# A change to a kernel

A Trainium2 kernel in Tile. Each change is traced through the code before it is run; then its result is given, and at the end why.

## The inputs

From the reference program:

~~~python
kernel_name = 'mk_recurrent_d1_jaxref_r4_78e0d2'
~~~

The reference program's inputs, by name, type and shape:

~~~text
L0_attn_x: float32 [8, 512, 512]
L0_attn_Wq: float32 [512, 512]
L0_attn_Wk: float32 [512, 512]
L0_attn_Wv: float32 [512, 512]
L0_attn_Wo: float32 [512, 512]
L0_attn_Wg1: float32 [512, 32]
L0_attn_Wg2: float32 [32, 512]
L0_attn_norm_weight: float32 [512]
L0_ffn_gate_w: float32 [16, 512]
L0_ffn_Wg: float32 [16, 512, 128]
L0_ffn_Wu: float32 [16, 512, 128]
L0_ffn_Wd: float32 [16, 128, 512]
L0_ffn_sWg: float32 [512, 128]
L0_ffn_sWu: float32 [512, 128]
L0_ffn_sWd: float32 [128, 512]
L0_ffn_shared_gate_w: float32 [512, 1]
~~~

## The kernel

This version passes the check below. Parts that the changes do not touch are left out, as marked.

~~~python
from contextlib import ExitStack, contextmanager, nullcontext
import numpy as np
import concourse.bass as bass
import concourse.tile as tile
from concourse import mybir
from concourse._compat import with_exitstack
from concourse.ap import dram_disjoint_views
F32 = mybir.dt.float32
F16 = mybir.dt.float16
I32 = mybir.dt.int32
U32 = mybir.dt.uint32
AF = mybir.ActivationFunctionType
ALU = mybir.AluOpType
AX = mybir.AxisListType
P = 128
B, N, D = 8, 512, 512
H, HD = 16, 32
G, HG = 4, 4
C = 128
NC = N // C
NT = B * NC
KC = D // P
E, F, TOPK = 16, 128, 4
EA = E + 1
RK = HD
Q = 32
LN_EPS, RMS_EPS = 1e-5, 1e-6
BASE = 10000.0
NB = (B * N * TOPK + E * (P - 1)) // P
WE = KC * 2 * F + D
TMP = 4
FIRST = 2
NBQ = -(-NB // 4)
QUAD = 4
GROUP = 16
SWAP = [(i + HD // 2) % HD for i in range(HD)]
def shape_constants():
# ... lines 38 to 44 left out
    dq = np.exp(lam[:, None] * (i[None, :] + f(1.0)))
    c["dq"] = np.repeat(dq.reshape(G, HG, 1, C), HD, axis=2).reshape(G, P, C).transpose(1, 0, 2)
    c["dk"] = np.exp(lam[None, :] * (f(C) - f(1.0) - i[:, None]))
    lc = np.exp(lam * f(C))
    c["lamc"] = np.repeat(lc.reshape(G, HG, 1), HD, axis=2).reshape(G, P).T
    half = HD // 2
    theta = (f(BASE) ** (f(-2.0) * np.arange(half, dtype=f) / f(HD))).astype(f)
    ang = (np.arange(N, dtype=f)[None, :] * theta[:, None]).astype(f)
    c["cos"] = np.tile(np.cos(ang), (2 * HG, 1))
    c["sin"] = np.tile(np.concatenate([-np.sin(ang), np.sin(ang)], axis=0), (HG, 1))
    c["ident"] = np.eye(P)
    sel = np.zeros((P, H - HG + Q))
    exp = np.zeros((H, G, P))
# ... lines 58 to 62 left out
    c["four"] = np.tile(np.eye(Q), (P // Q, P // Q))
    c["fold"] = np.tile(np.eye(Q)[:, :EA], (P // Q, 1))
    c["tri"] = np.triu(np.ones((P, P)), 1)
    c["iota_e"] = np.tile(np.arange(E), (P, 1))
    c["reset"] = np.tile((np.arange(NT) > 0)[None], (P, E)).reshape(P, E * NT)
    out = {k: np.ascontiguousarray(v.reshape(P, -1), dtype=f) for k, v in c.items()}
    out["exp"] = exp.reshape(H, D).astype(f)
    out["iota_b"] = (np.arange(P, dtype=f)[:, None] // Q * NBQ + np.arange(NBQ, dtype=f)).astype(f)
    out["whole"] = np.tile(np.arange(NB), (P, 1)).astype(np.float16)
    out["token"] = (
        np.arange(NT)[None, :] * P + np.arange(P)[:, None] - B * N // 2).astype(np.float16)
    return out
@with_exitstack
def tile_block(ctx: ExitStack, tc: tile.TileContext, a: dict, out: bass.AP):
    nc = tc.nc
    PSUM = bass.MemoryType.PSUM
    x = a["x"]
    dram = ctx.enter_context(tc.tile_pool(name="dram", bufs=1, space=bass.MemoryType.DRAM))
    const = ctx.enter_context(tc.tile_pool(name="const", bufs=1))
    pp = ctx.enter_context(tc.tile_pool(name="pp", bufs=1, space=PSUM))
    def bank(tag, name):
        return pp.tile([P, 512], F32, tag=tag, name=name, bufs={"a": 4, "k": 1, "m": 1, "d": 2}[tag])
    xn_d = dram.tile([B * N, D + E], F32, name="xn_d", tag="xn_d")
    xT_d = [dram.tile([P, KC * N], F32, name=f"xT_d{b}", tag=f"xT_d{b}") for b in range(B)]
    sh_d = [dram.tile([N, D], F32, name=f"sh_d{b}", tag=f"sh_d{b}") for b in range(B)]
    s_d = [dram.tile([N, D], F32, name=f"s_d{b}", tag=f"s_d{b}") for b in range(FIRST)]
    y_d = dram.tile([NB * P, D], F32, name="y_d", tag="y_d")
    def load(pool, name, shape, dt=F32):
        t = pool.tile(shape, dt, tag=name, name=name, bufs=1)
        flat = t if len(shape) == 2 else t.rearrange(
            "p a b -> p (a b)" if len(shape) == 3 else "p a b c -> p (a b c)")
        nc.sync.dma_start(flat, a[name])
        return t
    def load_w(pool, name):
        t = pool.tile([P, KC, D], F32, tag=name, name=name, bufs=1)
        nc.sync.dma_start(t, a[name].rearrange("(k p) n -> p k n", p=P))
        return t
    root = const.tile([P, 1], F32, tag="root", name="root")
    nc.vector.memset(root, -0.5)
    eps_rms = const.tile([P, 1], F32, tag="eps_rms", name="eps_rms")
    nc.vector.memset(eps_rms, RMS_EPS)
# ... lines 104 to 107 left out
    att = ctx.enter_context(tc.tile_pool(name="att", bufs=1, side="left"))
    scr1 = left.enter_context(tc.tile_pool(name="scr1", bufs=1, side="left"))
    p1 = right.enter_context(tc.tile_pool(name="p1", bufs=1, side="right"))
    xs_of = {}
    def load_x(b):
        t = p1.tile([P, NC, D], F32, tag="x", name=f"x_{b}", bufs=3)
        rows = x[b].rearrange("(t p) d -> p t d", p=P)
        for ts in [slice(i, i + 1) for i in range(NC)] if b == 0 else [slice(0, NC)]:
            nc.sync.dma_start(t[:, ts, :], rows[:, ts, :])
        xs_of[b] = t
    load_x(0)
    ident = load(const, "ident", [P, P])
    rt_w = load(p1, "rt_w", [P, KC, Q])
    fold = load(p1, "fold", [P, EA])
    load_x(1)
    sw = p1.tile([P, WE], F32, tag="sw", name="sw", bufs=1)
    nc.sync.dma_start(sw, a["experts"][:, E, :])
    iota_e = load(p1, "iota_e", [P, E])
    tri = load(p1, "tri", [P, P])
    reset = load(p1, "reset", [P, E * NT])
    token = load(const, "token", [P, NT], F16)
    whole = load(const, "whole", [P, NB], F16)
    iota_b = load(p1, "iota_b", [P, NBQ])
    ones = p1.tile([P, P], F32, tag="ones", name="ones")
    nc.vector.memset(ones, 1.0)
    load_x(2)
    wv = load_w(const, "wv")
    wg1 = load(const, "wg1", [P, KC, Q])
    wg2 = load(const, "wg2", [P, P])
    four = load(const, "four", [P, P])
# ... lines 138 to 149 left out
    w4 = p1.tile([P, NT, TOPK], F32, tag="w4", name="w4")
    posi = const.tile([P, TOPK, NT], I32, tag="posi", name="posi")
    sp = const.tile([P, 2, TOPK * NT], F16, tag="slot", name="sp")
    eoff = const.tile([P, 2, NBQ], I32, tag="eoff", name="eoff")
    def of_block(what, i):
        return eoff[i // NBQ * Q : i // NBQ * Q + 1, what, i % NBQ : i % NBQ + 1]
    idx = p1.tile([P, TOPK, NT], F32, tag="idx", name="idx")
    last_pe = []
    @contextmanager
    def on_pe():
        with tc.issue_after(last_pe[-1]) if last_pe else nullcontext():
            yield
        traced = nc.cur_bb.bb.instructions
        last_pe.append(next(
            i for i in reversed(traced) if i.engine == mybir.EngineType.PE))
    def behind(engine):
        last = next(
            (i for i in reversed(nc.cur_bb.bb.instructions) if i.engine == engine), None)
        return tc.issue_after(last) if last else nullcontext()
    POOL, DVE, ACT = (
        mybir.EngineType.Pool, mybir.EngineType.DVE, mybir.EngineType.Activation)
    xT_of, xT1_of, plT_of, lg_of, h1_of, sg_of = ({} for _ in range(6))
    oh = p1.tile([P, TOPK, E, NT], F32, tag="oh", name="oh")
    mask = p1.tile([P, E, NT], F32, tag="mask", name="mask")
    def norm(b):
        xs = xs_of[b]
        mv = p1.tile([P, NC, 2], F32, tag="mv", name=f"mv_{b}", bufs=2)
        rstd = p1.tile([P, NC], F32, tag="rstd", name=f"rstd_{b}", bufs=2)
        tiles = [slice(t, t + 1) for t in range(NC)] if b == 0 else [slice(0, NC)]
        def stand(engine):
            return behind(engine) if b < 2 else nullcontext()
        def center(ts):
            for t in range(ts.start, ts.stop):
                with stand(DVE):
                    nc.vector.tensor_scalar(
                        xs[:, t, :], xs[:, t, :], mv[:, t, 0:1], rstd[:, t : t + 1],
                        ALU.subtract, ALU.mult)
        for i, ts in enumerate(tiles):
            for t in range(ts.start, ts.stop):
                st = p1.tile([P, 6], F32, tag="st", name=f"st_{b}_{t}", bufs=4)
                with stand(DVE):
                    nc.vector.bn_stats(st, xs[:, t, :])
                with stand(DVE):
                    nc.vector.bn_aggr(mv[:, t, :], st)
            with stand(POOL):
                nc.gpsimd.tensor_scalar(rstd[:, ts], mv[:, ts, 1], LN_EPS, None, ALU.add)
            with stand(POOL):
                nc.gpsimd.tensor_tensor(
                    rstd[:, ts], rstd[:, ts],
                    root.to_broadcast([P, ts.stop - ts.start]), ALU.pow)
            if i:
                center(tiles[i - 1])
        center(tiles[-1])
        nc.sync.dma_start(
            xn_d[b * N : (b + 1) * N, :D].rearrange("(t p) d -> p t d", p=P), xs)
    def turn(b):
        xs = xs_of.pop(b)
        if b:
            xT = p1.tile([P, KC, N], F32, tag="xT1", name=f"xT1_{b}", bufs=2)
        else:
            xT = xT_of[b] = att.tile([P, KC, N], F32, tag="xT", name=f"xT_{b}", bufs=1)
        xT1_of[b] = xT
        for t in range(NC):
            ps = bank("a", f"psT_{b}_{t}")
            with on_pe():
                for k in range(KC):
                    nc.tensor.transpose(
                        ps[:, k * P : (k + 1) * P], xs[:, t, k * P : (k + 1) * P], ident)
            nc.scalar.copy(
                xT[:, :, t * P : (t + 1) * P], ps.rearrange("p (k n) -> p k n", n=P))
        if b:
            nc.sync.dma_start(xT_d[b], xT.rearrange("p k n -> p (k n)"))
    def route_1(b):
        plT = bank("a", f"plT_{b}")
        with on_pe():
            for k in range(KC):
                nc.tensor.matmul(
                    plT[k * Q : (k + 1) * Q, :], lhsT=rt_w[:, k, :], rhs=xT1_of[b][:, k, :],
                    start=True, stop=True)
        lT = p1.tile([P, N], F32, tag="lT", name=f"lT_{b}", bufs=1)
        nc.vector.tensor_copy(lT, plT)
        plT_of[b] = lT
    def route_2(b):
        lT = plT_of.pop(b)
        pl = bank("a", f"pl_{b}")
        with on_pe():
            for t in range(NC):
                nc.tensor.matmul(
                    pl[:, t * EA : (t + 1) * EA], lhsT=lT[:, t * P : (t + 1) * P], rhs=fold,
                    start=True, stop=True)
        lg = p1.tile([P, NC, EA], F32, tag="lg", name=f"lg_{b}", bufs=2)
        nc.vector.tensor_copy(lg.rearrange("p t e -> p (t e)"), pl[:, : NC * EA])
        sg = p1.tile([P, NC], F32, tag="sg", name=f"sg_{b}", bufs=2)
        nc.scalar.activation(sg, lg[:, :, E], AF.Sigmoid)
        sg_of[b] = sg
        mx = p1.tile([P, NC, 8], F32, tag="mx", name=f"mx_{b}", bufs=2)
        ix = p1.tile([P, NC, 8], U32, tag="ix", name=f"ix_{b}", bufs=2)
# ... lines 247 to 252 left out
        e4 = p1.tile([P, NC, TOPK], F32, tag="e4", name=f"e4_{b}", bufs=2)
# ... lines 254 to 256 left out
        den = p1.tile([P, NC], F32, tag="den", name=f"den_{b}", bufs=2)
        nc.vector.tensor_reduce(den, e4, axis=AX.X, op=ALU.add)
        nc.vector.reciprocal(den, den)
        nc.vector.tensor_tensor(
            w4[:, bt, :], e4, den.unsqueeze(2).to_broadcast([P, NC, TOPK]), ALU.mult)
        for q in range(TOPK):
            nc.vector.tensor_tensor(
                oh[:, q, :, bt], idx[:, q, bt].unsqueeze(1).to_broadcast([P, E, NC]),
                iota_e.unsqueeze(2).to_broadcast([P, E, NC]), ALU.is_equal)
        for q in range(1, TOPK):
            nc.vector.tensor_tensor(
                mask[:, :, bt], mask[:, :, bt] if q > 1 else oh[:, 0, :, bt], oh[:, q, :, bt],
                ALU.add)
    def share_1(b):
        pg = bank("m", f"pg_{b}")
        pu = bank("d", f"pu_{b}")
        for ps, o in ((pg, 0), (pu, F)):
            with on_pe():
                for k in range(KC):
                    nc.tensor.matmul(
                        ps, lhsT=sw[:, k * 2 * F + o : k * 2 * F + o + F],
                        rhs=xT1_of[b][:, k, :], start=(k == 0), stop=(k == KC - 1))
        sl = p1.tile([P, N], F32, tag="sl", name=f"sl_{b}", bufs=2)
        nc.scalar.activation(sl, pg, AF.Silu)
        h = p1.tile([P, N], F32, tag="h1", name=f"h1_{b}", bufs=2)
        nc.vector.tensor_tensor(h, sl, pu, ALU.mult)
        h1_of[b] = h
    def share_2(b):
        h, sg = h1_of.pop(b), sg_of.pop(b)
        xT1_of.pop(b)
        sh = p1.tile([P, NC, D], F32, tag="sh1", name=f"sh1_{b}", bufs=2)
        for t in range(NC):
            py = bank("dmaa"[t], f"pys_{b}_{t}")
            with on_pe():
                nc.tensor.matmul(
                    py, lhsT=h[:, t * P : (t + 1) * P], rhs=sw[:, KC * 2 * F :],
                    start=True, stop=True)
            if t % 2:
                nc.vector.tensor_scalar(sh[:, t, :], py, sg[:, t : t + 1], None, ALU.mult)
            else:
                nc.scalar.activation(sh[:, t, :], py, AF.Copy, scale=sg[:, t : t + 1])
        nc.sync.dma_start(sh_d[b].rearrange("(t p) d -> p t d", p=P), sh)
    def sort():
        wt = p1.tile([P, NT, E], F32, tag="h1", name="wt", bufs=2)
        wr = p1.tile([P, NT, E], F32, tag="sl", name="wr", bufs=2)
        for r in range(TOPK):
            nc.gpsimd.tensor_tensor(
                wr if r else wt, oh[:, r].rearrange("p e t -> p t e"),
                w4[:, :, r : r + 1].to_broadcast([P, NT, E]), ALU.mult)
            if r:
                nc.gpsimd.tensor_tensor(wt, wt, wr, ALU.add)
        nc.sync.dma_start(xn_d[:, D:].rearrange("(t p) e -> p t e", p=P), wt)
        mf = mask.rearrange("p e t -> p (e t)")
        total = p1.tile([P, E * NT], F32, tag="lT", name="total", bufs=1)
        at = p1.tile([P, E, NT], F32, tag="at", name="at")
        af = at.rearrange("p e t -> p (e t)")
        for to, by, name in ((total, ones, "total"), (af, tri, "before")):
            ps = bank("a", f"p{name}")
            with on_pe():
                nc.tensor.matmul(ps, lhsT=by, rhs=mf, start=True, stop=True)
            nc.scalar.copy(to, ps)
        yield
        incl = p1.tile([P, E, NT], F32, tag="incl", name="incl")
        fl = incl.rearrange("p e t -> p (e t)")
        with behind(DVE):
            nc.vector.tensor_tensor_scan(fl, reset, total, 0.0, ALU.mult, ALU.add)
        ci = p1.tile([P, E], I32, tag="ci", name="ci")
        with behind(DVE):
            nc.vector.tensor_scalar(ci, incl[:, :, NT - 1], float(P - 1), None, ALU.add)
        with behind(DVE):
            nc.vector.tensor_scalar(ci, ci, 7, None, ALU.logical_shift_right)
        nb = p1.tile([P, E], F32, tag="nb", name="nb")
        with behind(DVE):
            nc.vector.tensor_copy(nb, ci)
        end = p1.tile([P, E], F32, tag="end", name="end")
        with behind(DVE):
            nc.vector.tensor_tensor_scan(end, ones[:, :E], nb, 0.0, ALU.mult, ALU.add)
        with behind(DVE):
            nc.vector.tensor_tensor(nb, end, nb, ALU.subtract)
        with behind(DVE):
            nc.vector.tensor_scalar(nb, nb, float(P), None, ALU.mult)
        yield
        with behind(DVE):
# ... lines 340 to 342 left out
        with behind(DVE):
            nc.vector.tensor_tensor(at, at, nb.unsqueeze(2).to_broadcast([P, E, NT]), ALU.add)
        yield
        oa = p1.tile([P, TOPK, E, NT], F32, tag="x", name="oa", bufs=3)
        pos = p1.tile([P, TOPK, NT], F32, tag="pos", name="pos")
        bl = p1.tile([P, 2, TOPK, NT], I32, tag="bl", name="bl")
        for r in range(TOPK):
            with behind(DVE):
                nc.vector.tensor_tensor(oa[:, r], oh[:, r], at, ALU.mult)
            with behind(DVE):
                nc.vector.tensor_reduce(
                    pos[:, r], oa[:, r].rearrange("p e t -> p t e"), axis=AX.X, op=ALU.add)
            with behind(DVE):
                nc.vector.tensor_copy(posi[:, r], pos[:, r])
# ... lines 357 to 364 left out
        cm = p1.tile([P, NBQ, E], F32, tag="xT1", name="cm", bufs=2)
# ... lines 366 to 369 left out
        ef = p1.tile([P, NBQ], F32, tag="ef", name="ef")
        with behind(DVE):
            nc.vector.tensor_reduce(ef, cm, axis=AX.X, op=ALU.add)
        with behind(DVE):
            nc.vector.tensor_scalar(eoff[:, 0], ef, float(E - 1), float(WE), ALU.min, ALU.mult)
        with behind(DVE):
            nc.vector.tensor_scalar(eoff[:, 1], ef, float(E - 1), float(D), ALU.min, ALU.add)
        yield
    def table(room):
        acc = room[:, :NB]
        free = [2 * NB + 2]
        half = room.bitcast(F16)
        quads = GROUP // QUAD
        def part(*shape):
            n = int(np.prod(shape))
            free[0] += n
            flat = half[:, free[0] - n : free[0]]
            return flat.rearrange("p (q j) -> p q j", j=QUAD) if len(shape) == 2 else (
                flat.rearrange("p (u q j) -> p u q j", u=quads, j=QUAD))
        count = part(NB, QUAD)
        nc.scalar.copy(count, whole.unsqueeze(2).to_broadcast([P, NB, QUAD]))
        homes = [(part(quads, P, QUAD), part(quads, NB, QUAD)) for _ in range(2)]
        def rows(of, n):
            return of.rearrange("p (u j) -> p u j", j=QUAD).unsqueeze(2).to_broadcast(
                [P, of.shape[-1] // QUAD, n, QUAD])
        def make(i):
            place, block = homes[i // GROUP % 2]
            for u in range(0, quads, 2):
                us = slice(u, u + 2)
                lists = slice(i + u * QUAD, i + (u + 2) * QUAD)
                first = lists.start % NT
                def counts(n):
                    return count[:, :n].unsqueeze(1).to_broadcast([P, 2, n, QUAD])
                nc.vector.tensor_tensor(
                    place[:, us], counts(P), rows(sp[:, 0, lists], P), ALU.is_equal)
                nc.vector.tensor_tensor(
                    place[:, us], place[:, us], rows(token[:, first : first + 2 * QUAD], P),
                    ALU.mult)
                nc.vector.tensor_tensor(
                    block[:, us], counts(NB), rows(sp[:, 1, lists], NB), ALU.is_equal)
        make(0)
        yield
        for i in range(0, TOPK * NT, GROUP):
            if i + GROUP < TOPK * NT:
                make(i + GROUP)
            yield
            place, block = homes[i // GROUP % 2]
            pn = bank("a", f"pn_{i}")
            for some in ((0, 5), (5, 10), (10, GROUP)):
                with on_pe():
                    for j in range(*some):
                        nc.tensor.matmul(
                            pn[:, :NB], lhsT=place[:, j // QUAD, :, j % QUAD],
                            rhs=block[:, j // QUAD, :, j % QUAD], start=(j == 0),
                            stop=(j == GROUP - 1))
                if some[1] == GROUP:
                    if i:
                        nc.vector.tensor_tensor(acc, acc, pn[:, :NB], ALU.add)
                    else:
                        nc.vector.tensor_copy(acc, pn[:, :NB])
                yield
        t = const.tile([P, NB], I32, tag="slot", name="slot")
# ... lines 432 to 434 left out
    def home(b):
        return other[0] if other and (b - FIRST) % 2 else att
    def load_xT(b):
        xT = home(b).tile([P, KC, N], F32, tag="xT", name=f"xT_{b}", bufs=1)
        nc.sync.dma_start(xT.rearrange("p k n -> p (k n)"), xT_d[b])
        xT_of[b] = xT
    slots = []
# ... lines 442 to 444 left out
    def value(b, t):
        if t == 0:
            v_of[b] = att.tile([P, NC, D], F32, tag="v", name=f"v_{b}", bufs=2)
        pv = bank("d" if t % 2 else "m", f"pv_{b}_{t}")
        for k in range(KC):
            with on_pe():
                nc.tensor.matmul(
                    pv, lhsT=xT_of[b][:, k, t * P : (t + 1) * P], rhs=wv[:, k, :],
                    start=(k == 0), stop=(k == KC - 1))
            between[0]()
        nc.scalar.copy(v_of[b][:, t, :], pv)
    def gate_1(b):
        pg1 = bank("a", f"pg1_{b}")
        with on_pe():
            for k in range(KC):
                nc.tensor.matmul(
                    pg1[k * Q : (k + 1) * Q, :], lhsT=wg1[:, k, :], rhs=xT_of[b][:, k, :],
                    start=True, stop=True)
        g1_of[b] = att.tile([P, N], F32, tag="tmp", name=f"g1_{b}", bufs=TMP)
        nc.vector.tensor_copy(g1_of[b], pg1)
    def gate_2(b):
        pf = bank("a", f"pf_{b}")
        with on_pe():
            nc.tensor.matmul(pf, lhsT=four, rhs=g1_of[b], start=True, stop=True)
        g1_of[b] = att.tile([P, N], F32, tag="tmp", name=f"g2_{b}", bufs=TMP)
        nc.vector.tensor_copy(g1_of[b], pf)
    def gate_3(b):
        on_of[b] = home(b).tile([P, G, N], F32, tag="on", name=f"on_{b}", bufs=1)
        g1 = g1_of.pop(b)
        p2s = [bank("a", f"p2_{b}_{g}") for g in range(G)]
        with on_pe():
            for g in range(G):
                gq = slice(g * Q, (g + 1) * Q)
                nc.tensor.matmul(
                    p2s[g], lhsT=wg2[gq, :], rhs=g1[gq, :], start=True, stop=True)
        for g in range(G):
            nc.scalar.activation(on_of[b][:, g, :], p2s[g], AF.Sigmoid)
    def rotated(b, g, n, w):
# ... lines 483 to 489 left out
        s = att.tile([P, N], F32, tag="tmp", name=f"s{n}_{b}_{g}", bufs=TMP)
        nc.scalar.activation(s, ps, AF.Silu)
        w_ = att.tile([P, N], F32, tag="tmp", name=f"sw{n}_{b}_{g}", bufs=TMP)
        nc.vector.stream_shuffle(w_, s, SWAP)
        r = att.tile([P, N], F32, tag=f"{n}T", name=f"{n}T_{b}_{g}", bufs=2)
# ... lines 495 to 498 left out
    def key(b, g):
        kT_of[g] = rotated(b, g, "k", wk)
    def query(b, g):
        qT_of[g] = rotated(b, g, "q", wq)
    def by_token(b, g):
        pk = bank("k", f"pk_{b}_{g}")
        with on_pe():
            for c in range(NC - 1):
                nc.tensor.transpose(
                    pk[:, c * P : (c + 1) * P], kT_of[g][:, c * C : (c + 1) * C], ident)
        kd = scr[0].tile([P, NC - 1, HG, HD], F32, tag="kd", name=f"kd_{b}_{g}")
        nc.vector.tensor_tensor(
            kd, pk[:, : (NC - 1) * P].rearrange("p (c h d) -> p c h d", c=NC - 1, d=HD),
            dk[:, g * HG : (g + 1) * HG].unsqueeze(1).unsqueeze(3).to_broadcast(
                [P, NC - 1, HG, HD]), ALU.mult)
        kd_of[g] = pk[:, (NC - 1) * P :], kd
    def scores(b, g):
# ... lines 516 to 523 left out
        kT, qT = kT_of.pop(g), qT_of.pop(g)
# ... lines 525 to 533 left out
        st = scr[0].tile([P, NC - 1, HD], F32, tag="state", name=f"state_{b}_{g}")
# ... lines 535 to 540 left out
        qd = scr[0].tile([P, NC - 1, C], F32, tag="qd", name=f"qd_{b}_{g}")
# ... lines 542 to 545 left out
        for j in range(HG):
            s = scr[0].tile([P, NC, C], F32, tag="sc", name=f"sc_{b}_{g}_{j}", bufs=4)
# ... lines 548 to 569 left out
    def squares(b):
        pr = bank("a", f"pr_{b}")
        for g in range(G):
            sq = scr[0].tile([P, N], F32, tag="sc", name=f"sq_{b}_{g}", bufs=4)
# ... lines 574 to 579 left out
        rs = att.tile([P, C], F32, tag="tmp", name=f"rs_{b}", bufs=TMP)
# ... lines 581 to 597 left out
    def project(b, t):
        pw = bank("d", f"pw_{b}_{t}")
        with on_pe():
            for g in range(G):
                nc.tensor.matmul(
                    pw, lhsT=on_of[b][:, g, t * P : (t + 1) * P], rhs=wo[:, g, :],
                    start=(g == 0), stop=(g == G - 1))
        return pw
    def enter(b, step=lambda: None):
        key(b, 0)
        step()
        query(b, 0)
        step()
        key(b, 1)
        step()
        by_token(b, 0)
        query(b, 1)
        step()
    def sequence(b, step, projected, before=None, defer=False, also=lambda: None):
        n = b + 1
        def project_tiles(q, ts):
            if q is not None:
                for t in ts:
                    projected(q, t, project(q, t))
        fill = ([0], [1], [2], [3], [], [], [], [])
        for g in range(G):
            scores(b, g)
            step()
            if g + 2 < G:
                key(b, g + 2)
            else:
                value(n, 2 * (g - 2))
            if g == 0 and b not in on_of:
                gate_3(b)
            if g + 1 < G:
# ... lines 633 to 635 left out
            if g + 2 < G:
                query(b, g + 2)
                if g + 3 == G and n not in xT_of:
                    load_xT(n)
            elif defer:
# ... lines 641 to 644 left out
            if fill[2 * g + 1] == [NC - 1]:
                on_of.pop(before, None)
            output(b, g)
            step()
        v_of.pop(b)
        if n == FIRST:
            gate_1(n)
# ... lines 652 to 654 left out
            gate_2(n)
            return
        if defer:
            gate_3(n)
# ... lines 659 to 671 left out
        also()
        if not defer:
            for gate, half in ((gate_1, [0, 1]), (gate_2, [2, 3])):
                gate(n)
                project_tiles(b, half)
                also()
            on_of.pop(b)
        step()
    def last_sequence(b, step, projected, before):
        pbs_of, sums = {}, []
        def squares_of(g):
            sq = scr[0].tile([P, N], F32, tag="sq", name=f"sq_{b}_{g}", bufs=2)
            nc.scalar.activation(sq, on_of[b][:, g, :], AF.Square)
            pr = bank("k" if g + 1 == G else "a", f"pr_{b}_{g}")
            with on_pe():
                for c in range(NC):
                    nc.tensor.matmul(
                        pr[c * Q : (c + 1) * Q, :C], lhsT=sel[:, H - HG - g * HG :][:, :Q],
                        rhs=sq[:, c * C : (c + 1) * C], start=True, stop=True)
            rs = att.tile([P, C], F32, tag="tmp", name=f"rs_{b}_{g}", bufs=TMP)
            nc.scalar.activation(rs, pr[:, :C], AF.Sqrt, bias=eps_rms, scale=1.0)
            nc.vector.reciprocal(rs, rs)
            rs_of[g] = rs
        def normed_of(g):
            rs = rs_of.pop(g)
            pbs = [bank(tag, f"pb_{b}_{g}_{c}")
                   for c, tag in enumerate("mddk" if g + 1 == G else "aaaa")]
            with on_pe():
                for c in range(NC):
                    cq = slice(c * Q, c * Q + H)
                    nc.tensor.matmul(
                        pbs[c][:, :C], lhsT=wge[cq, g * P : (g + 1) * P], rhs=rs[cq, :],
                        start=True, stop=True)
            for c in range(NC):
                oc = on_of[b][:, g, c * C : (c + 1) * C]
                nc.vector.tensor_tensor(oc, oc, pbs[c][:, :C], ALU.mult)
        def add_up(t, groups):
            if t == len(sums):
                sums.append(bank("a", f"pw_{b}_{t}"))
            with on_pe():
                for g in groups:
                    nc.tensor.matmul(
                        sums[t], lhsT=on_of[b][:, g, t * P : (t + 1) * P], rhs=wo[:, g, :],
                        start=(g == 0), stop=(g == G - 1))
        def project_before(t):
            projected(before, t, project(before, t))
# ... lines 718 to 740 left out
        step()
        add_up(2, (0, 1))
        add_up(0, (2,))
        add_up(1, (2,))
        normed_of(G - 1)
        step()
        add_up(3, (0, 1, 2))
        add_up(2, (2,))
        for t in range(NC):
            add_up(t, (3,))
            projected(b, t, sums[t])
        step()
    def spill(b, t, pw):
        s = att.tile([P, D], F32, tag="tmp", name=f"so_{b}_{t}", bufs=TMP)
        nc.scalar.copy(s, pw)
        nc.sync.dma_start(s_d[b][t * P : (t + 1) * P, :], s)
    def first():
        for b in range(B):
            if b + 3 < B:
                load_x(b + 3)
            route_1(b)
            yield
            share_1(b)
            yield
            if b + 2 < B:
                norm(b + 2)
            if b + 1 < B:
                turn(b + 1)
                yield
            route_2(b)
            yield
            share_2(b)
            yield
        next(sorting)
    sorting = sort()
    norm(0)
    turn(0)
    norm(1)
    pieces = first()
    for _ in range(5):
        next(pieces)
    for g in range(G):
        nc.vector.tensor_scalar(wo[:, g, :], wo[:, g, :], nw[:, g : g + 1], None, ALU.mult)
    given = 0
    def along():
        nonlocal given
        given += 9
        while given >= 5:
            given -= 5
            next(pieces, None)
# ... lines 791 to 799 left out
    for _ in sorting:
        pass
    right.close()
    exps = right.enter_context(
        tc.tile_pool(name="exps", bufs=1, side="right", reuse_waits="tile"))
    wexp = exps.tile([P, EA - 1, WE], F32, tag="wexp", name="wexp")
    wflat = wexp.rearrange("p e w -> p (e w)")
    LATE = 4
    for e in range(E - LATE):
        nc.sync.dma_start(wexp[:, e, :], a["experts"][:, e, :])
    filling = table(wflat[:, (E - LATE) * WE :])
    next(filling)
    between[0] = lambda: next(filling, None)
    sequence(1, lambda: None, spill)
    for _ in filling:
        pass
    between[0] = lambda: None
    slot = slots[0]
    for e in range(E - LATE, E):
        nc.sync.dma_start(wexp[:, e, :], a["experts"][:, e, :])
    left.close()
    blkp = left.enter_context(
        tc.tile_pool(name="blkp", bufs=1, side="left", reuse_waits="tile"))
    xg_of, xt_of, off_of, h_of, hT_of, done, gone = {}, {}, {}, {}, {}, [], []
    def gather(i):
        xg = blkp.tile([P, D + E], F32, tag="xg", name=f"xg_{i}", bufs=5)
        nc.gpsimd.indirect_dma_start(
            out=xg, out_offset=None, in_=xn_d,
            in_offset=bass.IndirectOffsetOnAxis(ap=slot[:, i : i + 1], axis=0))
        xg_of[i] = xg
    def transpose_x(i):
        with tc.issue_after(done[-1]) if done else nullcontext():
            _, (off_of[i],) = nc.values_load_multi_w_load_instructions(
                of_block(0, i), engines=[mybir.EngineType.PE], min_val=0,
                max_val=(E - 1) * WE, bass_reorder=False,
                skip_runtime_bounds_check_because="sort() takes the minimum with the last place")
        xg = xg_of[i]
        pt = bank("a", f"pt_{i}")
        for k in range(KC):
            nc.tensor.transpose(
                pt[:, k * P : (k + 1) * P], xg[:, k * P : (k + 1) * P], ident)
        xt = att.tile([P, KC, P], F32, tag="qT" if i % 2 else "kT", name=f"xt_{i}", bufs=2)
        nc.scalar.copy(xt.rearrange("p k t -> p (k t)"), pt)
        xt_of[i] = xt
    def gate_up(i):
        off = off_of[i]
        xt = xt_of.pop(i)
        pg = bank("k" if i % 2 else "m", f"pgu_{i}")
        for k in range(KC):
            nc.tensor.matmul(
                pg[:, : 2 * F], lhsT=xt[:, k, :], rhs=wflat[:, bass.ds(off + k * 2 * F, 2 * F)],
                start=(k == 0), stop=(k == KC - 1))
        sl = blkp.tile([P, F], F32, tag="sl", name=f"slb_{i}")
        nc.scalar.activation(sl, pg[:, :F], AF.Silu)
        nc.vector.tensor_tensor(sl, sl, pg[:, F : 2 * F], ALU.mult)
        h_of[i] = sl
    def transpose_h(i):
        ph = bank("a", f"ph_{i}")
        done.append(nc.tensor.transpose(ph[:, :P], h_of.pop(i), ident).ins)
        hT = blkp.tile([F, P], F32, tag="hT", name=f"hT_{i}")
        nc.vector.tensor_copy(hT, ph[:, :P])
        hT_of[i] = hT
    def down(i):
        py = bank("d", f"py_{i}")
        nc.tensor.matmul(
            py, lhsT=hT_of.pop(i), rhs=wflat[:, bass.ds(off_of.pop(i) + KC * 2 * F, D)],
            start=True, stop=True)
        with tc.issue_after(gone[-1]) if gone else nullcontext():
            _, (at,) = nc.values_load_multi_w_load_instructions(
                of_block(1, i), engines=[mybir.EngineType.DVE], min_val=D,
                max_val=D + E - 1, bass_reorder=False,
                skip_runtime_bounds_check_because="sort() takes the minimum with the last place")
        y = att.tile([P, D], F32, tag="tmp", name=f"y_{i}", bufs=TMP)
        gone.append(nc.vector.tensor_scalar(
            y, py, xg_of.pop(i)[:, bass.ds(at, 1)], None, ALU.mult).ins)
        nc.sync.dma_start(y_d[i * P : (i + 1) * P, :], y)
    for i in range(3):
        gather(i)
    for t in range(NC):
        spill(FIRST - 1, t, project(FIRST - 1, t))
        if t in (1, 2):
            transpose_x(t - 1)
    on_of.pop(FIRST - 1)
    for i in range(NB + 1):
        if i < NB:
            gate_up(i)
        if i == 2:
            gate_3(FIRST)
        if i + 2 < NB:
            transpose_x(i + 2)
        if i + 3 < NB:
            gather(i + 3)
        if i:
            down(i - 1)
        if i < NB:
            transpose_h(i)
    left.close()
    right.close()
    scr2 = left.enter_context(
        tc.tile_pool(name="scr2", bufs=1, side="left", reuse_waits="tile"))
    comb = right.enter_context(
        tc.tile_pool(name="comb", bufs=1, side="right", reuse_waits="tile"))
    def mixture(b, t):
        g = b * NC + t
        m = comb.tile([P, D], F32, tag="m", name=f"m_{b}_{t}", bufs=12)
        nc.sync.dma_start(m, sh_d[b][t * P : (t + 1) * P, :])
        s = None
        if b < FIRST:
            s = comb.tile([P, D], F32, tag="s", name=f"s_{b}_{t}", bufs=4)
            nc.sync.dma_start(s, s_d[b][t * P : (t + 1) * P, :])
        ys = []
        for r in range(TOPK):
            yg = comb.tile([P, D], F32, tag="yg", name=f"yg_{b}_{t}_{r}", bufs=14)
            with behind(POOL):
                nc.gpsimd.indirect_dma_start(
                    out=yg, out_offset=None, in_=y_d,
                    in_offset=bass.IndirectOffsetOnAxis(ap=posi[:, r, g : g + 1], axis=0))
            ys.append(yg)
            yield
        with behind(POOL):
            nc.gpsimd.tensor_tensor(ys[0], ys[0], ys[1], ALU.add)
        yield
        with behind(POOL):
            nc.gpsimd.tensor_tensor(ys[2], ys[2], ys[3], ALU.add)
        with behind(DVE):
            nc.vector.tensor_tensor(m, m, ys[0], ALU.add)
# ... lines 926 to 931 left out
        yield
        if s is not None:
            last(b, t, m, s)
        else:
            m_of[b, t] = m
    def last(b, t, m, s):
        xo = comb.tile([P, D], F32, tag="xo", name=f"xo_{b}_{t}", bufs=4)
        nc.sync.dma_start(xo, x[b, t * P : (t + 1) * P, :])
        with behind(DVE):
            nc.vector.tensor_tensor(m, m, s, ALU.mult)
        if b + 1 == B and t % 2:
            with behind(DVE):
                nc.vector.tensor_tensor(xo, xo, m, ALU.add)
        else:
            with behind(POOL):
                nc.gpsimd.tensor_tensor(xo, xo, m, ALU.add)
        nc.sync.dma_start(out[b, t * P : (t + 1) * P, :], xo)
    m_of, active, steps = {}, [], [0, 0]
    waiting = [(q, t) for q in range(FIRST) for t in range(NC)]
# ... lines 951 to 955 left out
    def advance():
        if steps[1] < len(tiles) and steps[0] * 5 >= steps[1] * 11:
            active.append(mixture(*tiles[steps[1]]))
            steps[1] += 1
        steps[0] += 1
        order = active[:]
        while order:
            f = order.pop(0)
            if next(f, f) is f:
                active.remove(f)
            order.reverse()
    def finish(b, t, pw):
        while (b, t) not in m_of:
            advance()
        last(b, t, m_of.pop((b, t)), pw)
    scr[0] = scr2
    other.append(comb)
    enter(FIRST)
    for b in range(FIRST, B):
        if b + 1 < B:
            load_xT(b + 1)
            sequence(b, advance, finish, b - 1 if b > FIRST else None, True)
        else:
            last_sequence(b, advance, finish, b - 1)
    while active or steps[1] < len(tiles):
        advance()
    right.close()
# ... lines 983 to 987 left out
):
    import concourse.bacc as bacc
    from concourse.bass_utils import run_bass_kernel_spmd
    def arr(v):
        return np.asarray(v)
    def by_rows(w):
        w = arr(w)
        lead = w.shape[:-2]
        return np.moveaxis(w.reshape(*lead, KC, P, F), -3, -2)
    def side_by_side(g, u, d):
        gu = np.concatenate([by_rows(g), by_rows(u)], axis=-1)
        return np.concatenate([gu.reshape(*gu.shape[:-2], KC * 2 * F), arr(d)], axis=-1)
    routed = side_by_side(L0_ffn_Wg, L0_ffn_Wu, L0_ffn_Wd)
    shared = side_by_side(L0_ffn_sWg, L0_ffn_sWu, L0_ffn_sWd)
    experts = np.concatenate([routed, shared[None]], axis=0).transpose(1, 0, 2)
    rt = np.zeros((D, Q), dtype=np.float32)
    rt[:, :E] = arr(L0_ffn_gate_w).T
    rt[:, E:EA] = arr(L0_ffn_shared_gate_w)
    given = {
        "x": arr(L0_attn_x), "wq": arr(L0_attn_Wq), "wk": arr(L0_attn_Wk), "wv": arr(L0_attn_Wv),
        "wo": arr(L0_attn_Wo),
        "nw": arr(L0_attn_norm_weight).reshape(G, P).T,
        "rt_w": rt.reshape(KC, P, Q).transpose(1, 0, 2).reshape(P, KC * Q),
        "experts": experts,
        **shape_constants(),
    }
    given["wg1"] = arr(L0_attn_Wg1).reshape(KC, P, RK).transpose(1, 0, 2).reshape(P, KC * RK)
    given["wg2"] = arr(L0_attn_Wg2).reshape(RK, G, P).transpose(1, 0, 2).reshape(G * RK, P)
    wge = np.zeros((P // Q, Q, D), dtype=np.float32)
    wge[:, :H] = given.pop("exp")
    given["wge"] = wge.reshape(P, D)
    nc = bacc.Bacc("TRN2", target_bir_lowering=False, num_devices=1)
    arrays, aps = {}, {}
    for name, v in given.items():
        v = np.ascontiguousarray(v)
        arrays[f"in_{name}"] = v
        aps[name] = nc.dram_tensor(
            f"in_{name}", v.shape, mybir.dt.from_np(v.dtype), kind="ExternalInput").ap()
    out = nc.dram_tensor("out_0", (B, N, D), F32, kind="ExternalOutput").ap()
    with tile.TileContext(nc) as tc:
        tile_block(tc, aps, out)
    r = run_bass_kernel_spmd(nc, [arrays], core_ids=[0])
    return r.results[0]["out_0"]
~~~

## The check

Each version is built for the chip and then run in the instruction-level simulator with its race detector on. The run must end, and the outputs must be finite and agree with the reference within bounds. A version can fail by a data race, a semaphore race, a deadlock, NaN or inf, wrong values, a read of memory that it has not written, or a refusal by the build. The simulator fills memory that was never written with NaN and refuses most reads of bytes that still belong to an earlier tile. Tile gives a tile its slot at its first write; tiles of one tag take their slots in the order in which the code first writes them, while other ready work may be reordered; a deadlock over slots is found when the kernel is built. The race detector takes semaphore waits and drains, with what follows from them, as order. Queue order serves between TensorE's matmuls and transposes, except in the row-tile case below; on another engine it does not order a compute instruction's write after an earlier compute instruction's read, whatever the distance. It also counts as data races, when nothing orders them, two engines on one PSUM bank and 32-partition quadrant, reads included; two matmuls from different row tiles of one tiling mode into one bank and quadrant; and two Pool instructions in which different Q7 cores both read or both write the same 16 partitions, the cores being counted from each operand's start partition. A wait on an engine's compute instruction covers its earlier compute instructions. Most reads of SBUF or PSUM bytes last written under another tensor's name are refused, padding included.

## Change 1, to the kernel above

~~~diff
--- before.py
+++ after.py
@@ -9,6 +9,7 @@
 F16 = mybir.dt.float16
 I32 = mybir.dt.int32
 U32 = mybir.dt.uint32
+U16 = mybir.dt.uint16
 AF = mybir.ActivationFunctionType
 ALU = mybir.AluOpType
 AX = mybir.AxisListType
@@ -82,7 +83,7 @@
     pp = ctx.enter_context(tc.tile_pool(name="pp", bufs=1, space=PSUM))
     def bank(tag, name):
         return pp.tile([P, 512], F32, tag=tag, name=name, bufs={"a": 4, "k": 1, "m": 1, "d": 2}[tag])
-    xn_d = dram.tile([B * N, D + E], F32, name="xn_d", tag="xn_d")
+    xn_d = dram.tile([B * N, 2 * (D + E)], U16, name="xn_d", tag="xn_d")
     xT_d = [dram.tile([P, KC * N], F32, name=f"xT_d{b}", tag=f"xT_d{b}") for b in range(B)]
     sh_d = [dram.tile([N, D], F32, name=f"sh_d{b}", tag=f"sh_d{b}") for b in range(B)]
     s_d = [dram.tile([N, D], F32, name=f"s_d{b}", tag=f"s_d{b}") for b in range(FIRST)]
@@ -200,10 +201,19 @@
             if i:
                 center(tiles[i - 1])
         center(tiles[-1])
-        nc.sync.dma_start(
-            xn_d[b * N : (b + 1) * N, :D].rearrange("(t p) d -> p t d", p=P), xs)
+    def halves(b):
+        xs = xs_of[b]
+        for t in range(NC):
+            hs = p1.tile([P, 2 * D], U16, tag="hs", name=f"hs_{b}_{t}", bufs=3)
+            with behind(POOL):
+                nc.gpsimd.tensor_copy(
+                    hs.rearrange("p (h d) -> p h d", h=2),
+                    xs[:, t, :].bitcast(U16).rearrange("p (d h) -> p h d", h=2))
+            g = b * NC + t
+            nc.sync.dma_start(xn_d[g * P : (g + 1) * P, : 2 * D], hs)
+        xs_of.pop(b)
     def turn(b):
-        xs = xs_of.pop(b)
+        xs = xs_of[b]
         if b:
             xT = p1.tile([P, KC, N], F32, tag="xT1", name=f"xT1_{b}", bufs=2)
         else:
@@ -284,18 +294,18 @@
     def share_2(b):
         h, sg = h1_of.pop(b), sg_of.pop(b)
         xT1_of.pop(b)
-        sh = p1.tile([P, NC, D], F32, tag="sh1", name=f"sh1_{b}", bufs=2)
         for t in range(NC):
+            sh = p1.tile([P, D], F32, tag="sh1", name=f"sh1_{b}_{t}", bufs=5)
             py = bank("dmaa"[t], f"pys_{b}_{t}")
             with on_pe():
                 nc.tensor.matmul(
                     py, lhsT=h[:, t * P : (t + 1) * P], rhs=sw[:, KC * 2 * F :],
                     start=True, stop=True)
             if t % 2:
-                nc.vector.tensor_scalar(sh[:, t, :], py, sg[:, t : t + 1], None, ALU.mult)
+                nc.vector.tensor_scalar(sh, py, sg[:, t : t + 1], None, ALU.mult)
             else:
-                nc.scalar.activation(sh[:, t, :], py, AF.Copy, scale=sg[:, t : t + 1])
-        nc.sync.dma_start(sh_d[b].rearrange("(t p) d -> p t d", p=P), sh)
+                nc.scalar.activation(sh, py, AF.Copy, scale=sg[:, t : t + 1])
+            nc.sync.dma_start(sh_d[b][t * P : (t + 1) * P, :], sh)
     def sort():
         wt = p1.tile([P, NT, E], F32, tag="h1", name="wt", bufs=2)
         wr = p1.tile([P, NT, E], F32, tag="sl", name="wr", bufs=2)
@@ -305,7 +315,9 @@
                 w4[:, :, r : r + 1].to_broadcast([P, NT, E]), ALU.mult)
             if r:
                 nc.gpsimd.tensor_tensor(wt, wt, wr, ALU.add)
-        nc.sync.dma_start(xn_d[:, D:].rearrange("(t p) e -> p t e", p=P), wt)
+        nc.sync.dma_start(
+            xn_d[:, 2 * D :].rearrange("(t p) e -> p t e", p=P),
+            wt.bitcast(U16))
         mf = mask.rearrange("p e t -> p (e t)")
         total = p1.tile([P, E * NT], F32, tag="lT", name="total", bufs=1)
         at = p1.tile([P, E, NT], F32, tag="at", name="at")
@@ -756,6 +768,7 @@
         nc.sync.dma_start(s_d[b][t * P : (t + 1) * P, :], s)
     def first():
         for b in range(B):
+            halves(b)
             if b + 3 < B:
                 load_x(b + 3)
             route_1(b)
@@ -820,28 +833,37 @@
     left.close()
     blkp = left.enter_context(
         tc.tile_pool(name="blkp", bufs=1, side="left", reuse_waits="tile"))
-    xg_of, xt_of, off_of, h_of, hT_of, done, gone = {}, {}, {}, {}, {}, [], []
+    ROW = 2 * (D + E)
+    more = att.tile([P, 2 * NC * D], U16, tag="v", name="more", bufs=2)
+    homes = [blkp.tile([P, ROW], U16, tag=f"xg{j}", name=f"xg{j}") for j in range(4)]
+    homes += [more[:, j * ROW : (j + 1) * ROW] for j in range(3)]
+    pl_of, xt_of, off_of, h_of, hT_of, done, gone = {}, {}, {}, {}, {}, [], []
+    def row(i):
+        return homes[i % len(homes)]
     def gather(i):
-        xg = blkp.tile([P, D + E], F32, tag="xg", name=f"xg_{i}", bufs=5)
-        nc.gpsimd.indirect_dma_start(
-            out=xg, out_offset=None, in_=xn_d,
-            in_offset=bass.IndirectOffsetOnAxis(ap=slot[:, i : i + 1], axis=0))
-        xg_of[i] = xg
-    def transpose_x(i):
+        if i < NB:
+            nc.gpsimd.indirect_dma_start(
+                out=row(i), out_offset=None, in_=xn_d,
+                in_offset=bass.IndirectOffsetOnAxis(ap=slot[:, i : i + 1], axis=0))
+    def turn_rows(i):
+        if i < NB:
+            pl_of[i] = att.tile([P, 2 * KC, P], U16, tag="kT", name=f"pl_{i}", bufs=2)
+            nc.sync.dma_start_transpose(pl_of[i], row(i)[:, : 2 * D])
+    def join(i):
+        if i < NB:
+            xt = att.tile([P, KC, P], F32, tag="qT", name=f"xt_{i}", bufs=2)
+            nc.scalar.copy(
+                xt.rearrange("p k t -> p (k t)").bitcast(U16).rearrange("p (n h) -> p h n", h=2),
+                pl_of.pop(i).rearrange("p (h k) t -> p h (k t)", h=2))
+            xt_of[i] = xt
+    def gate_up(i):
+        if not 0 <= i < NB:
+            return
         with tc.issue_after(done[-1]) if done else nullcontext():
             _, (off_of[i],) = nc.values_load_multi_w_load_instructions(
                 of_block(0, i), engines=[mybir.EngineType.PE], min_val=0,
                 max_val=(E - 1) * WE, bass_reorder=False,
                 skip_runtime_bounds_check_because="sort() takes the minimum with the last place")
-        xg = xg_of[i]
-        pt = bank("a", f"pt_{i}")
-        for k in range(KC):
-            nc.tensor.transpose(
-                pt[:, k * P : (k + 1) * P], xg[:, k * P : (k + 1) * P], ident)
-        xt = att.tile([P, KC, P], F32, tag="qT" if i % 2 else "kT", name=f"xt_{i}", bufs=2)
-        nc.scalar.copy(xt.rearrange("p k t -> p (k t)"), pt)
-        xt_of[i] = xt
-    def gate_up(i):
         off = off_of[i]
         xt = xt_of.pop(i)
         pg = bank("k" if i % 2 else "m", f"pgu_{i}")
@@ -849,17 +871,21 @@
             nc.tensor.matmul(
                 pg[:, : 2 * F], lhsT=xt[:, k, :], rhs=wflat[:, bass.ds(off + k * 2 * F, 2 * F)],
                 start=(k == 0), stop=(k == KC - 1))
-        sl = blkp.tile([P, F], F32, tag="sl", name=f"slb_{i}")
+        sl = blkp.tile([P, F], F32, tag="sl", name=f"slb_{i}", bufs=2)
         nc.scalar.activation(sl, pg[:, :F], AF.Silu)
         nc.vector.tensor_tensor(sl, sl, pg[:, F : 2 * F], ALU.mult)
         h_of[i] = sl
     def transpose_h(i):
+        if not 0 <= i < NB:
+            return
         ph = bank("a", f"ph_{i}")
         done.append(nc.tensor.transpose(ph[:, :P], h_of.pop(i), ident).ins)
-        hT = blkp.tile([F, P], F32, tag="hT", name=f"hT_{i}")
+        hT = blkp.tile([F, P], F32, tag="hT", name=f"hT_{i}", bufs=2)
         nc.vector.tensor_copy(hT, ph[:, :P])
         hT_of[i] = hT
     def down(i):
+        if not 0 <= i < NB:
+            return
         py = bank("d", f"py_{i}")
         nc.tensor.matmul(
             py, lhsT=hT_of.pop(i), rhs=wflat[:, bass.ds(off_of.pop(i) + KC * 2 * F, D)],
@@ -871,28 +897,26 @@
                 skip_runtime_bounds_check_because="sort() takes the minimum with the last place")
         y = att.tile([P, D], F32, tag="tmp", name=f"y_{i}", bufs=TMP)
         gone.append(nc.vector.tensor_scalar(
-            y, py, xg_of.pop(i)[:, bass.ds(at, 1)], None, ALU.mult).ins)
+            y, py, row(i).bitcast(F32)[:, bass.ds(at, 1)], None, ALU.mult).ins)
         nc.sync.dma_start(y_d[i * P : (i + 1) * P, :], y)
-    for i in range(3):
+    for i in range(4):
         gather(i)
     for t in range(NC):
         spill(FIRST - 1, t, project(FIRST - 1, t))
-        if t in (1, 2):
-            transpose_x(t - 1)
+        if t < 2:
+            turn_rows(t)
+        elif t == 2:
+            join(0)
     on_of.pop(FIRST - 1)
-    for i in range(NB + 1):
-        if i < NB:
-            gate_up(i)
+    for i in range(NB + 2):
+        turn_rows(i + 2)
+        gate_up(i)
         if i == 2:
             gate_3(FIRST)
-        if i + 2 < NB:
-            transpose_x(i + 2)
-        if i + 3 < NB:
-            gather(i + 3)
-        if i:
-            down(i - 1)
-        if i < NB:
-            transpose_h(i)
+        join(i + 1)
+        transpose_h(i - 1)
+        down(i - 2)
+        gather(i + 4)
     left.close()
     right.close()
     scr2 = left.enter_context(
~~~

### Trace

1. The hunks in order.
 - `U16` is added.
 - `xn_d` becomes `[B * N, 2 * (D + E)]` U16: 1056 elements, 2112 bytes a row, the same bytes as 528 F32.
 - `norm` loses its store. `halves(b)` adds Pool copies into `hs` (p1, 3 slots), a store to `xn_d`, and `xs_of.pop(b)`; `turn` no longer pops.
 - `share_2` uses per-token-tile `sh1` tiles, 5 slots of 2048 bytes, with a store each.
 - `sort` stores `wt` as U16.
 - `first` calls `halves(b)`.
 - The block phase has four fixed `xg{j}` homes plus three slices of `more` (att, tag `v`), a DMA transpose into `pl` (tag `kT`), a ScalarE `join` into `xt` (tag `qT`), offset loads moved into `gate_up`, `sl` and `hT` with 2 slots, and new pipeline distances.

2. Halves, layout. `xs[:, t, :].bitcast(U16)` is [P, 1024] with element 2d+h. `"p (d h) -> p h d"` gives [P, 2, 512] with step 2, and the output is contiguous, so `hs` holds 512 low halves and then 512 high halves. Could the fp32 datapath lose bits? Each element is an integer below 65536, and the Trainium skill's vector page puts exactness below 2^24 for fp32 conversion. Arbitrary float bits are read as integers, so no NaN arises. Pool touches SBUF only, and both operands start at partition 0, so each Q7 core keeps its own 16 partitions.

3. Halves, lifetime. Setup runs `norm(0)`, `turn(0)`, `norm(1)`, then `first()` runs `halves(0)` before `load_x(3)`. Is `x_0` still named? `turn` now reads `xs_of[b]` without a pop, so yes. At b=1, `turn(1)` ran in the previous trip and `halves(1)` pops before `load_x(4)`. At b=7, `halves(7)` follows `norm(7)` (trip 5) and `turn(7)` (trip 6). Tag `x` has 3 slots: `x_3` waits for the release of `x_0`, whose last readers are the PE transposes and the Pool copies, all traced earlier. `oa` comes after trip 7, when nothing holds a slot for a later piece.

4. Could `behind(POOL)` close a cycle? For `halves(b)` the last traced Pool instruction is from `norm(b+1)` or earlier. That needs `x_{b+1}`, loaded after `halves(b-2)`. The dependencies go backward only. The stores free `hs` slots without needing Pool.

5. Space in p1. `hs` adds 3*2048 = 6144 bytes. `sh1` goes from 2*8192 = 16384 to 5*2048 = 10240, which is 6144 less. The net is 0. In blkp, 5*2112 + 512 + 512 = 11584 becomes 4*2112 + 1024 + 1024 = 10496. Both sums fit where the old ones did.

6. `share_2`. Each `sh` is fully written by one DVE or ScalarE instruction and stored to rows `t * P : (t + 1) * P`, the same rows as `(t p)`. Banks d, m, a, a are unchanged.

7. `sort` store. `wt.bitcast(U16)` is [P, 32, 32]; `xn_d[:, 2 * D :]` rearranged is [P, 32, 32]. Columns 1024 to 1055 hold the raw F32 bits of the weights. Every column of a row is written: 0 to 1023 by `halves`, the rest here. The gather therefore reads nothing unwritten.

8. Homes. `more` is 4096 U16 = 8192 bytes, equal to a `v` tile, and 3*1056 = 3168 elements fit. Tag order is v_0, v_1, v_2, more, v_3. `more` is first written by `gather(4)` in trip 0; `value(2, ...)` wrote v_2 in `sequence(1)`, so `more` takes v_1's slot, after `v_of.pop(b)` and v_1's last reader. Is v_3 able to get in? `value(3, ...)` runs in `sequence(2)`, after the block loop has read `more` for the last time. No reader of `more` waits for v_3.

9. Home reuse with 7 homes. At trip i, `gather(i + 4)` overwrites the home of block i-3, whose `down` ran in trip i-1. Trip 3 gives gather(7) into home 0, with down(0) done in trip 2. Trip 138 gives gather(142), whose home last held block 135, with down(135) in trip 137. NB = 18416 // 128 = 143, so the guards stop at 142. The bytes stay in one tile name, and the write-after-read waits come from tracked accesses to it.

10. DMA transpose legality. It is issued from `nc.sync`, which is HWDGE, as the DMA page of the Trainium skill demands; it writes SBUF with 2-byte elements and 128 partitions. Its constraint asks for 32-byte alignment. Are the slices of `more` aligned? 2112 = 66*32, so offsets 0, 2112 and 4224 all are. That page names bf16 and fp16 for 2-byte elements; U16 has the same width and transposing moves bytes, yet a builder that tests for dtype names would refuse it. No printed line settles that, and the page's rule reads as one about width. The output [P, 8, 128] for a [128, 1024] input also rests on the builder's block form; element counts match.

11. Crossbar hazards. The page warns of two transposing streams. The only transposing DMAs are these on SP; the gathers from Pool are plain. There are no remote writes. One stream remains, so the warning does not bite.

12. Values through `join`. `pl[p, c, t]` = row[t, c*128+p]: c 0..3 are low halves of k = c, 4..7 high halves. `"p (h k) t -> p h (k t)"` is [P, 2, 512]. The output `"p (n h) -> p h n"` over xt's U16 view writes element 2n+h with n = k*128+t. So xt[p, k, t] recovers x[t, k*128+p], the layout of the old PE transpose. Little-endian order matches between `halves` and `join`. Even if ScalarE computes in fp32, the integers are exact. The whole 2048 bytes of `xt` are written before `gate_up`.

13. Slots of `pl` and `xt`. Prelude: turn_rows(0), turn_rows(1), join(0). Trip 0: turn_rows(2) needs pl_0 free, and join(0) has read it; gate_up(0); join(1). Trip i: turn_rows(i+2) needs pl_i, read by join(i) in trip i-1; join(i+1) needs xt_{i-1}, read by gate_up(i-1). The last: turn_rows(142) in trip 140, join(142) in trip 141, gate_up(142) in trip 142. Sizes of 2048 bytes match the `kT` and `qT` tiles.

14. The tail. Trip i traces gate_up(i), transpose_h(i-1), down(i-2). slb_i needs slb_{i-2}, read by transpose_h(i-2) in trip i-1. hT_{i-1} needs hT_{i-3}, read by down(i-3) in trip i-1. Trip 144 = NB+1 runs down(142). `pgu` alternates k and m, and bank i-2 was drained by DVE before transpose_h(i-2) on PE. No cycle appears.

15. Registers. `off_of[i]` is live from gate_up(i) to down(i): three at once, against four before. For trips 0 and 1 `done` is empty, as the old code had for its first three loads; each load still depends on `eoff`.

16. `down` operand. `row(i).bitcast(F32)` is [P, 528]; `at` lies in 512..527, in bounds. The slice starts are multiples of 4 bytes. This is the raw F32 weight, stored by step 7.

17. At `i == 2`, `gate_3(FIRST)` takes four `a` banks, which were held only by short-lived `ph` tiles, and its sigmoids drain them. `on_of.pop(FIRST - 1)` precedes it.

18. Weighing: layouts, slots, sizes and pipeline distances all agree. The riskiest new access is the SBUF-to-SBUF transpose of a `more` slice into a 3-D U16 tile; 66*32 = 2112 and the 2-byte width support it. The remaining risk is a builder refusal over dtype or output form. The forecast is a pass.

Verdict before the run: it passes the check (chance of passing: 82 in 100).

### Result

The version passed the check. It also gave the right result on a Trainium2 chip.

## Why change 1 passed

A near version produced NaN or inf:

~~~text
NonfiniteError: hs_0_0_237 has 115 nan elements, 0.17547607421875%
~~~

From that version to this one (the hunks that bear on the fault; 3 others are left out):

~~~diff
--- before.py
+++ after.py
@@ -84,5 +84,5 @@
     def bank(tag, name):
         return pp.tile([P, 512], F32, tag=tag, name=name, bufs={"a": 4, "k": 1, "m": 1, "d": 2}[tag])
-    xn_d = dram.tile([B * N, D + E], F32, name="xn_d", tag="xn_d")
+    xn_d = dram.tile([B * N, 2 * (D + E)], U16, name="xn_d", tag="xn_d")
     xT_d = [dram.tile([P, KC * N], F32, name=f"xT_d{b}", tag=f"xT_d{b}") for b in range(B)]
     sh_d = [dram.tile([N, D], F32, name=f"sh_d{b}", tag=f"sh_d{b}") for b in range(B)]
@@ -205,11 +205,11 @@
         xs = xs_of[b]
         for t in range(NC):
-            hs = p1.tile([P, D], F32, tag="hs", name=f"hs_{b}_{t}", bufs=3)
+            hs = p1.tile([P, 2 * D], U16, tag="hs", name=f"hs_{b}_{t}", bufs=3)
             with behind(POOL):
                 nc.gpsimd.tensor_copy(
-                    hs.bitcast(U16).rearrange("p (h d) -> p h d", h=2),
+                    hs.rearrange("p (h d) -> p h d", h=2),
                     xs[:, t, :].bitcast(U16).rearrange("p (d h) -> p h d", h=2))
             g = b * NC + t
-            nc.sync.dma_start(xn_d[g * P : (g + 1) * P, :D], hs)
+            nc.sync.dma_start(xn_d[g * P : (g + 1) * P, : 2 * D], hs)
         xs_of.pop(b)
     def turn(b):
@@ -832,7 +834,7 @@
     blkp = left.enter_context(
         tc.tile_pool(name="blkp", bufs=1, side="left", reuse_waits="tile"))
-    ROW = D + E
-    more = att.tile([P, NC, D], F32, tag="v", name="more", bufs=2).rearrange("p t d -> p (t d)")
-    homes = [blkp.tile([P, ROW], F32, tag=f"xg{j}", name=f"xg{j}") for j in range(4)]
+    ROW = 2 * (D + E)
+    more = att.tile([P, 2 * NC * D], U16, tag="v", name="more", bufs=2)
+    homes = [blkp.tile([P, ROW], U16, tag=f"xg{j}", name=f"xg{j}") for j in range(4)]
     homes += [more[:, j * ROW : (j + 1) * ROW] for j in range(3)]
     pl_of, xt_of, off_of, h_of, hT_of, done, gone = {}, {}, {}, {}, {}, [], []
~~~

The easiest break is in how the split halves are declared. `halves` puts 512 low halves and then 512 high halves into each row. Two adjacent low halves form an arbitrary 32-bit pattern, some of which are NaN as F32.

In this version `hs = p1.tile([P, 2 * D], U16, ...)` keeps them as integers. `xn_d`, the `xg{j}` homes and `more` are U16 as well. Only columns 512 to 527 are read as F32, through `row(i).bitcast(F32)` in `down`, and those hold real weights stored by `wt.bitcast(U16)`.

The near version wrote the same bytes through `hs.bitcast(U16)` into a tile declared `[P, D], F32`. Its message counts 115 NaN elements in an `hs` tile. 115 of 128 * 512 = 65536 is 0.17547607421875%, exactly the printed share, so the check counted F32 elements of that tile. Which access triggered the check is not printed. The rule is inferred from the message and the diff: where a DMA reads a tile in its floating dtype, finiteness is judged in that dtype, even where the bytes are only carried.

The copy's values would survive even an fp32 conversion: each is an integer below 65536, and the vector page of the Trainium skill gives exactness below 2^24 in fp32. With seven homes, `gather(i + 4)` reuses the home of block i-3, read by `down(i-3)` one trip earlier.

The trace in hindsight. The forecast was right. Steps 2, 9, 12 and 16 carry it: integer copies, home distance, interleave and F32 weight column. Step 2's "no NaN arises" is true here, but it looks only at the copy's input view; no step asks what dtype the destination tile declares, which is what separated the near version. Step 4 is false in "the last traced Pool instruction is from `norm(b+1)` or earlier": at b=7 there is no `norm(8)`, and the last one in the printed lines is the final copy of `halves(6)`, traced after `norm(7)`; dependencies still run backward. The result settles step 10's doubts: the builder accepts U16 and the 3-D output, and the chip result was right. Steps 8 and 17 touch `sequence`, partly left out.

To carry over. When a change packs split or reordered halves of floats into a buffer, check the dtype declared for every tile that carries them, DRAM included, and confirm that only bytes holding whole floats are viewed as F32.
